# A change to a kernel

A Trainium2 kernel in raw Bass. Each change is traced through the code before it is run; then its result is given, and at the end why.

## The inputs

The reference program's inputs, by name, type and shape:

~~~text
x: float32 [50000, 128]
src: int32 [25000]
dst: int32 [25000]
edge_attr_9: float32 [25000, 9]
edge_type_16: int32 [25000]
edge_type_8: int32 [25000]
L0_gnn_weight: float32 [8, 128, 128]
L0_gnn_root: float32 [128, 128]
L0_gnn_bias: float32 [128]
L1_gnn_self_weight: float32 [128, 128]
L1_gnn_bases: float32 [2, 128, 128]
L1_gnn_base_weights: float32 [16, 2]
L2_gnn_w0: float32 [32, 1, 32]
L2_gnn_w1: float32 [32, 1, 32]
L2_gnn_w2: float32 [32, 1, 32]
L2_gnn_w3: float32 [32, 1, 32]
L2_gnn_w4: float32 [32, 1, 32]
L3_gnn_W_msg: float32 [128, 128]
L3_gnn_b_msg: float32 [128]
L3_gnn_W_att: float32 [256, 1]
L3_gnn_b_att: float32 [1]
L3_gnn_W_ih: float32 [384, 128]
L3_gnn_b_ih: float32 [384]
L3_gnn_W_hh: float32 [384, 128]
L3_gnn_b_hh: float32 [384]
L3_gnn_gamma: float32 [128]
L3_gnn_beta: float32 [128]
~~~

## The kernel

This version passes the check below. Parts that the changes do not touch are left out, as marked.

~~~python
import math
from contextlib import ExitStack
import numpy as np
import concourse.bass as bass
from concourse import mybir
from concourse.alu_op_type import AluOpType as ALU
F32 = mybir.dt.float32
I32 = mybir.dt.int32
ACT = mybir.ActivationFunctionType
AX_X = mybir.AxisListType.X
P = 128
N_NODES, D = 50000, 128
N_EDGES = 25000
J = 4
GROUP = J * P
GROUPS = -(-N_NODES // GROUP)
ROWS = GROUPS * GROUP
ITERS = -(-N_EDGES // GROUP)
TILES = ITERS * J
EDGES = TILES * P
# ... lines 21 to 25 left out
R0, R1, R2 = 8, 2, 9
N_TYPE16 = 16
PB = 512
# ... lines 29 to 74 left out
                out[p, 4 + j, 1:] = w121[i, j, :] * n1
    return out
NODE_TILES = ROWS // P
NT = 2 * J
LAST = ITERS - 1
# ... lines 80 to 85 stand in the diff
    full = spherical_constants()
    out = np.zeros((P, 7), np.float32)
    for p in range(P):
        if p < 32:
            assert all(abs(full[p, 1 + j, 1 + k]) < 1e-9 for j in range(3) for k in range(3) if j != k)
# ... lines 91 to 101 left out
class Step:
    def __init__(self, value, par, half):
        self.value, self.par, self.half = value, par, half
    def plus(self, n):
        return Step(self.value + n, (self.par + n) % 2, self.half + (self.par + n) // 2)
    def at_least(self, n):
        return not isinstance(self.value, int) or self.value >= n
def number(n):
    return Step(n, n % 2, n // 2)
def build(nc, x, src, dst, dst_next, dst_flat, type8_flat, attr, type16, type8, w_rel, root, bias, self_w, bases, base_w,
          w0, w1, w2, w3, w4, w_msg, b_msg, w_att, b_att, w_ihT, b_ih, w_hhT, b_hh, gamma, beta,
          sph, sph_cols, out):
    with ExitStack() as ctx:
# ... lines 115 to 117 left out
        def sems(*names):
            new = [nc.alloc_semaphore(name=n) for n in names]
            phase_sems.extend(new)
            return new
# ... lines 122 to 127 left out
        newT = table("newT", D, ROWS)
        passed = ctx.enter_context(nc.semaphore("passed"))
        def wait_apart(eng, sem, value):
            eng.wait_ge(sem, value)
            eng.sem_inc(passed, 1)
        def first(it):
            return isinstance(it, int) and it == 0
        ident = sb("ident", P, P)
# ... lines 136 to 140 left out
        wide = sb("wide", P, EDGES)
        dst_row = wide[:].bitcast(I32)
        dump_f = sb("dump_f", P, 1)
        repeat = sb("repeat", P, TILES)
        coef = sb("coef", P, TILES * R2)
        w_all = sb("w_all", P, R2 * P)
        b_row = sb("b_row", P, D)
        gx_flat, gd_flat = sb("gx", P, 2 * J * W), sb("gd", P, 2 * J * W)
        gx, gd = (t[:, 0:2 * J * D].rearrange("p (a j d) -> p a j d", a=2, j=J) for t in (gx_flat, gd_flat))
        hs = sb("hs", P, 2, J, D)
        hd = sb("hd", P, J, D)
        hT = sb("hT", P, GROUP)
        aT = sb("aT", P, GROUP)
        prod = sb("prod", P, 2, R2 * D)
        msg = sb("msg", P, J, D)
        comb = sb("comb", P, J, D)
        stats = sb("stats", P, 2 * J, 6)
        mv = sb("mv", P, 2 * J, 2)
        rstd, shift = sb("rstd", P, 2 * J), sb("shift", P, 2 * J)
# ... lines 160 to 245 stand in the diff
                    dve.bn_aggr(mv[:, 0, :], coef[:, 0:GROUPS * 6]).then_inc(v_s, 1)
                    dve.wait_ge(v_s, 1)
                    dve.tensor_scalar(std[:, 0:1], mv[:, 0, 1:2], EPS, None, ALU.add).then_inc(v_s, 1)
                    dve.wait_ge(sd_s, 1)
                    dve.reciprocal(rstd[:, 0:1], std[:, 0:1]).then_inc(v_s, 1)
                    dve.wait_ge(v_s, 3)
                    dve.tensor_tensor(gb[:, 2:3], rstd[:, 0:1], gb[:, 0:1], ALU.mult).then_inc(v_s, 1)
                    dve.wait_ge(v_s, 4)
                    dve.scalar_tensor_tensor(out=shift[:, 0:1], in0=mv[:, 0, 0:1], scalar=-1.0,
# ... lines 255 to 271 stand in the diff
            @block.sync
            def _(sp):
                sp.dma_start(src_i[:], src).then_inc(ld, 16)
                sp.dma_start(dst_i[:], dst).then_inc(ld, 16)
                sp.dma_start(b_row[:], bias.broadcast_to([P, D])).then_inc(ld, 16)
                sp.wait_ge(ld, 48)
            @block.gpsimd
            def _(pool):
                pool.memset(ident[:], 0.0).then_inc(const, 1)
                pool.wait_ge(const, 1)
                pool.affine_select(out=ident[:], in_=ident[:], compare_op=ALU.not_equal, fill=1.0,
                                   base=0, pattern=[[-1, P]], channel_multiplier=1).then_inc(const, 1)
            @block.vector
            def _(dve):
                dve.wait_ge(ld, 48)
                dve.tensor_copy(dst_f[:], dst_i[:]).then_inc(conv, 1)
                dve.wait_ge(conv, 1)
# ... lines 289 to 295 left out
        ld, const, step, picked, pe_done = sems("plan_ld", "plan_const", "plan_step", "plan_pick", "plan_pe")
        with nc.Block() as block:
# ... lines 298 to 316 left out
            def _(sp):
                ends_dram = dst_flat.rearrange("a (c p q) -> p c (a q)", c=2, p=HALF)[:, :, P - 1:P]
                with nc.allow_non_contiguous_dma(reason="one word for each edge tile"):
                    sp.dma_start(ends_i, ends_dram.rearrange("p c q -> p (c q)")).then_inc(ld, 16)
                sp.dma_start(next_i, dst_next).then_inc(ld, 16)
                sp.dma_start(by_edge_i, dst_flat.rearrange("a (c p q) -> p c (a q)", c=2, p=HALF)).then_inc(ld, 16)
                sp.wait_ge(ld, 48)
# ... lines 324 to 376 left out
            def _(pe):
# ... lines 378 to 381 left out
                for c in range(2):
                    mm = pe.matmul(psum[:, 1, c * HALF:(c + 1) * HALF], ones[0:HALF, :], diag[c],
# ... lines 384 to 388 left out
                for w in range(2):
                    for c in range(2):
                        mm = pe.matmul(psum[:, 3 + w, 0:NODE_TILES], by_edge[:, c * P:(c + 1) * P],
# ... lines 392 to 394 left out
        def sorted_program(own):
# ... lines 396 to 399 left out
            x1, x2, x3 = table("x1_w", ROWS, W), table("x2_w", ROWS, W), table("x3_w", ROWS, W)
            nx, nh = own_sb("nx", P, 2, NT, W), own_sb("nh", P, NT, D)
            gxw, gdw = (t[:].rearrange("p (a j d) -> p a j d", a=2, j=J) for t in (gx_flat, gd_flat))
            xb = gd[:].rearrange("p a j d -> p (a j) d")
            nhT = own_sb("nhT", P, 2, GROUP)
            res = own_sb("res", P, 2, NT, W)
            newT_now = res[:].rearrange("p a j d -> p a (j d)")[:, :, 0:NT * P]
            sel = own_sb("sel", P, 2, 2 * J, P)
            masked = own_sb("masked", P, R0, GROUP)
# ... lines 409 to 411 left out
            for q in "eno":
                st_of[q], mv_of[q] = own_sb(q + "_st", P, 2, NT, 6), own_sb(q + "_mv", P, 2, NT, 2)
                sd_of[q] = own_sb(q + "_sd", P, 2, NT)
                if q == "o":
                    rs_of[q], sh_of[q] = res[:, :, :, D], res[:, :, :, D + 1]
                else:
                    rs_of[q], sh_of[q] = own_sb(q + "_rs", P, 2, NT), own_sb(q + "_sh", P, 2, NT)
# ... lines 419 to 425 stand in the diff
                key = wide[:, 512:512 + TILES]
# ... lines 427 to 436 stand in the diff
                    sp.wait_ge(step, 4)
                    for c in range(2):
                        at = P + c * HALF * P
                        sp.dma_start(key_pad[:, at:at + HALF * P].rearrange("a (p q) -> p (a q)", q=P),
                                     flipped[:, c * P:(c + 1) * P]).then_inc(st, 16)
                    sp.wait_ge(st, 64)
                    def load(it, a):
                        sp.dma_start(rows[a], key_pad[:, bass.ds(it * GROUP, 6 * P)]
                                     .broadcast_to([P, 6 * P])).then_inc((k0, k1)[a], 16)
                    load(0, 0)
                    load(1, 1)
                    with sp.Fori(1, ITERS // 2) as m:
                        for a in range(2):
                            sp.wait_ge(dn, m * 2 + (a - 1))
# ... lines 451 to 456 stand in the diff
                    for c in range(2):
                        mm = pe.transpose(psum[0:HALF, 0, c * P:(c + 1) * P], key[:, c * HALF:(c + 1) * HALF],
                                          ident[:])
                    mm.then_inc(tr_s, 1)
                @block.vector
                def _(dve):
                    dve.memset(none, -1.0).then_inc(step, 1)
                    dve.wait_ge(ld, 16)
                    dve.tensor_copy(invcnt[:], kind_i).then_inc(step, 1)
                    dve.wait_ge(step, 2)
                    dve.scalar_tensor_tensor(out=key, in0=dst_f[:], scalar=float(R0), in1=invcnt[:],
                                             op0=ALU.mult, op1=ALU.add).then_inc(step, 1)
                    dve.wait_ge(tr_s, 1)
                    dve.tensor_copy(flipped, psum[0:HALF, 0, 0:2 * P]).then_inc(step, 1)
# ... lines 471 to 477 stand in the diff
                        dve.tensor_reduce(invcnt[:, bass.ds(it * J, J)], equal, AX_X, ALU.add).then_inc(dn, 1)
                        dve.wait_ge(dn, it + 1)
                    with dve.Fori(0, ITERS // 2) as m:
                        for a in range(2):
                            body(m * 2 + a, m, a)
                    body(ITERS - 1, ITERS // 2, 0)
# ... lines 484 to 496 left out
            def has(i, ahead):
                return not isinstance(i.value, int) or i.value + ahead <= LAST
# ... lines 499 to 514 left out
            def sums(pe, i, c, windows, bank, node_w):
                for j in range(J):
# ... lines 517 to 519 left out
                    for w in range(2):
                        mm = pe.matmul(o, sel[:, c, 2 * j + w, :],
                                       messages[:, bass.ds(windows[c * J + j] * D + w * D, D)],
                                       start=node_w is None and w == 0, stop=w == 1)
                return mm
            def fused(name, kind, x_in, x_out, weights, node_weight=None):
                dense = kind == 0 or kind == 1
                names = ["w", "ga0", "ga1", "nl0", "nl1", "st0", "st1", "kl0", "kl1", "index",
                         "e_stat", "e_mv", "e_var", "e_std", "e_rs", "e_sh",
# ... lines 529 to 535 stand in the diff
                n_w = len(weights) + (node_weight is not None)
                xin_w = D if kind == 0 else W
                gx_, nx_ = gxw[:, :, :, 0:xin_w], nx[:, :, :, 0:xin_w]
                row_tile = lambda tab, i: tab[bass.ds(i.value * (NT * P), NT * P), :].rearrange(
                    "(j p) d -> p j d", p=P)
                def stats_half(dve, which, n, q, tiles):
                    a = q.par
                    for k in range(n):
                        dve.bn_stats(st_of[which][:, a, k, :], tiles(k)).then_inc(s[which + "_stat"], 1)
# ... lines 545 to 551 left out
                def root_half(act, which, n, q):
                    act.wait_ge(s[which + "_var"], q.value + 1)
                    act.activation(sd_of[which][:, q.par, 0:n], sd_of[which][:, q.par, 0:n],
                                   ACT.Sqrt).then_inc(s[which + "_std"], 1)
                def scale_half(dve, which, n, q):
# ... lines 557 to 586 left out
                def sp_program(sp):
# ... lines 588 to 605 left out
                    def body(i):
                        if has(i, 3):
                            load_kinds(i.plus(3))
                        if has(i, 2):
                            load_nodes(i.plus(2))
                        sp.wait_ge(s["o_sh"], i.value + 1)
                        sp.dma_start(row_tile(x_out, i), res[:, i.par]).then_inc(st[i.par], 16)
                    steps(body)(sp)
                    sp.wait_ge(st[0], 16 * (LAST // 2 + 1))
                    sp.wait_ge(st[1], 16 * ((LAST + 1) // 2))
                def act_program(act):
                    def edge_relu(e):
# ... lines 618 to 621 left out
                            act.wait_ge(ga[a], e.half * 16 * J + 16 * J)
                        if e.at_least(2):
                            act.wait_ge(s["etr"], e.value - 1)
                        for k in range(J):
                            rs, sh = ((e_rs[:, a, k:k + 1], e_sh[:, a, k:k + 1]) if kind == 0 else
# ... lines 627 to 634 stand in the diff
                            if kind == 0:
                                act.activation(messages[:, bass.ds(t * D, D)], psum[:, 1, k * D:(k + 1) * D],
                                               ACT.Copy, scale=invcnt[:, bass.ds(t, 1)]).then_inc(s["msg"], 1)
                            elif kind == 1:
                                if k == 0 and e.at_least(1):
                                    act.wait_ge(s["msg"], e.value * J)
                                act.activation(prod[:, 0, k * D:(k + 1) * D],
                                               psum[:, 1, k * D:(k + 1) * D],
                                               ACT.Copy, scale=coef[:, bass.ds(t * R1, 1)]).then_inc(s["part"], 1)
                            else:
                                act.wait_ge(s["emm"], t + 1)
                                if k >= 2 or e.at_least(1):
                                    act.wait_ge(s["msg"], t - 1)
                                act.activation(product(k % 2)[:, :, 4], psum[:, (1, 4)[k % 2], 0:D], ACT.Copy,
                                               scale=coef[:, bass.ds(t * R2, 1)]).then_inc(s["part"], 1)
                    def node_relu(i):
# ... lines 651 to 656 left out
                        for k in range(NT):
                            rs, sh = ((n_rs[:, i.par, k:k + 1], n_sh[:, i.par, k:k + 1]) if kind == 0 else
                                      (nx_[:, i.par, k, D:D + 1], nx_[:, i.par, k, D + 1:D + 2]))
                            act.activation(nh[:, k, :], nx_[:, i.par, k, 0:D], ACT.Relu, bias=sh,
                                           scale=rs).then_inc(s["nh"], 1)
                    def node_evacuate(i, c):
                        act.wait_ge(s["ntr"], i.value * 2 + (c + 1))
                        if i.at_least(1):
                            act.wait_ge(s["ndone"], i.value * 2 + (c - 1))
                        act.activation(nhT[:, c, :], psum[:, 3 + c, :], ACT.Copy).then_inc(s["nev"], 1)
                    def next_relus(i):
                        if kind == 0:
                            if has(i, 3):
                                root_half(act, "e", J, i.plus(3))
                            if has(i, 1):
                                root_half(act, "n", NT, i.plus(1))
                        if has(i, 3):
# ... lines 674 to 695 stand in the diff
                def product(half):
# ... lines 697 to 702 stand in the diff
                        if kind == 0:
                            dve.wait_ge(kl[e.par], e.half * 16 + 16)
                            for r in range(R0):
                                dve.scalar_tensor_tensor(out=masked[:, r, :], in0=kinds[:, e.par, :],
                                                         scalar=float(r), in1=psum[:, 0, :], op0=ALU.is_equal,
                                                         op1=ALU.mult).then_inc(s["emask"], 1)
                        else:
                            dve.tensor_copy(hT[:], psum[:, 0, :]).then_inc(s["eev"], 1)
                    def edge_messages(e):
# ... lines 712 to 740 left out
                            dve.tensor_reduce(out, z, AX_X, ALU.add).then_inc(s["msg"], 1)
                    def residual(i, c):
# ... lines 743 to 751 left out
                        dve.tensor_tensor(res[:, i.par, c * J:(c + 1) * J, 0:D],
                                          psum[:, 5 + c, :].rearrange("p (j d) -> p j d", j=J),
                                          base, ALU.add).then_inc(s["res"], 1)
                    def next_stats(i):
# ... lines 756 to 759 left out
                        if has(i, 1):
                            q = i.plus(1)
                            dve.wait_ge(nl[q.par], q.half * 16 + 16)
                            stats_half(dve, "n", NT, q, lambda k: nx_[:, q.par, k, :])
                    def next_scales(i):
                        if has(i, 3):
                            scale_half(dve, "e", J, i.plus(3))
                        if has(i, 1):
                            scale_half(dve, "n", NT, i.plus(1))
# ... lines 769 to 776 stand in the diff
                            stats_half(dve, "e", J, e, lambda k: gx_[:, e.par, k, :])
                            scale_half(dve, "e", J, e)
                        bring_hT(e)
                        if kind != 0:
                            edge_messages(e)
# ... lines 782 to 807 stand in the diff
                    def edge_transpose(e):
                        if e.at_least(1):
# ... lines 810 to 834 stand in the diff
                            else:
                                if k >= 2 or e.at_least(1):
                                    pe.wait_ge(s["msg"], e.value * J + (k - 1))
                                pe.matmul(psum[:, (1, 4)[k % 2], 0:D], h, w_all[:, 0:D], start=True, stop=True)
                                mm = pe.matmul(psum[:, 2 + k % 2, C_W1:C_END], h, w_all[:, C_W1:C_END],
                                               start=True, stop=True)
                            mm.then_inc(s["emm"], 1)
                    def node_transpose(i, c):
                        if i.at_least(1):
                            pe.wait_ge(s["nev"], i.value * 2 + (c - 1))
                        for k in range(J):
                            pe.wait_ge(s["nh"], i.value * NT + (c * J + k + 1))
                            mm = pe.transpose(psum[:, 3 + c, k * P:(k + 1) * P], nh[:, c * J + k, :], ident[:])
                        mm.then_inc(s["ntr"], 1)
                    def node_sums(i, c, windows):
                        ready(pe, s["msg"], s["sel"], i, c)
                        if dense:
                            pe.wait_ge(s["nev"], i.value * 2 + (c + 1))
# ... lines 853 to 878 stand in the diff
                    block.gpsimd(pool_program)
                    block.scalar(act_program)
                    block.vector(dve_program)
                    block.tensor(pe_program)
                end_phase()
            def gated_layer(x_in):
                names = ["w", "bias", "sums", "ga0", "ga1", "nl0", "nl1", "st0", "st1", "index", "eh", "etr", "eev", "emm",
                         "dot", "att", "sig", "part", "msg", "sel", "nh", "ntr", "nev", "agg", "base", "atr",
                         "aT", "gate", "t1", "t2", "n", "d", "dz", "new", "res"]
                s = dict(zip(names, sems(*[f"s3_{n}" for n in names])))
                ga, nl, st = ([s[f"{q}{a}"] for a in range(2)] for q in ("ga", "nl", "st"))
# ... lines 890 to 897 left out
                BANK_R, BANK_Z, BANK_NH, BANK_NI = (2, 4), (3, 5), 6, 7
# ... lines 899 to 915 left out
                    def body(i):
                        if has(i, 4):
                            gather(i.plus(4))
# ... lines 919 to 929 left out
                    def body(i):
                        if has(i, 2):
                            load_nodes(i.plus(2))
                        sp.wait_ge(s["new"], i.value * 2 + 2)
                        sp.dma_start(newT[:, bass.ds(i.value * (NT * P), NT * P)],
                                     newT_now[:, i.par]).then_inc(st[i.par], 16)
# ... lines 936 to 954 left out
                    def edge_messages(e):
                        act.wait_ge(s["part"], e.value + 1)
                        act.wait_ge(s["sig"], e.value + 1)
                        for k in range(J):
                            act.activation(messages[:, bass.ds((e.value * J + k) * D, D)],
                                           prod[:, 0, k * D:(k + 1) * D], ACT.Copy,
                                           scale=att_s[:, e.par, 2, k:k + 1]).then_inc(s["msg"], 1)
# ... lines 962 to 1043 left out
                    def bring_hT(e):
                        dve.wait_ge(s["etr"], e.value + 1)
                        if e.at_least(1):
                            dve.wait_ge(s["emm"], e.value)
                        dve.tensor_copy(hT[:], psum[:, 0, :]).then_inc(s["eev"], 1)
# ... lines 1049 to 1088 left out
                    dve.tensor_tensor(bvec[:, 6:8], bvec[:, 0:2], bvec[:, 3:5], ALU.add).then_inc(s["bias"], 1)
# ... lines 1090 to 1118 left out
                def pe_program(pe):
                    def edge_transpose(e):
                        for k in range(J):
                            pe.wait_ge(s["eh"], e.value * 2 * J + (k + 1))
                            mm = pe.transpose(psum[:, 0, k * P:(k + 1) * P], hs[:, e.par, k, :], ident[:])
                        mm.then_inc(s["etr"], 1)
                    def edge_products(e):
                        pe.wait_ge(s["eev"], e.value + 1)
                        for k in range(J):
                            mm = pe.matmul(psum[:, 1, k * D:(k + 1) * D], hT[:, k * P:(k + 1) * P],
                                           w_all[:, 0:D], start=True, stop=True)
                        mm.then_inc(s["emm"], 1)
                    def half(i, c, windows):
# ... lines 1132 to 1134 left out
                        for k in range(J):
                            pe.wait_ge(s["nh"], i.value * NT + (c * J + k + 1))
                            mm = pe.transpose(psum[:, BANK_Z[c], k * P:(k + 1) * P], nh[:, c * J + k, :], ident[:])
# ... lines 1138 to 1150 left out
                        for k in range(J):
                            mm = pe.transpose(psum[:, 0, k * P:(k + 1) * P], summed[:, k * P:(k + 1) * P], ident[:])
# ... lines 1153 to 1168 left out
                    def body(i):
                        windows = load_windows(i, mybir.EngineType.PE)
                        half(i, 0, windows)
                        half(i, 1, windows)
                        if has(i, 3):
                            edge_transpose(i.plus(3))
                    steps(body)(pe)
                with nc.Block() as block:
                    block.sync(sp_program)
                    block.gpsimd(pool_program)
                    block.scalar(act_program)
                    block.vector(dve_program)
                    block.tensor(pe_program)
# ... lines 1182 to 1188 stand in the diff
            pairs = spherical_pairs()
            with nc.Block() as block:
                spread = prod[:, 0, 0:5 * 32].rearrange("p (k w) -> p k w", k=5)
                sph_s = prod[:, 1, 0:R2 * 4].rearrange("p (m c) -> p m c", m=R2)
                cols_s = prod[:, 1, 64:71]
                at3 = coef[:].rearrange("p (t m) -> p t m", m=R2)
                mix3 = mix[:].rearrange("p (t c) -> p t c", c=9)
                @block.sync
                def _(sp):
                    sp.dma_start(prod[:, 1, 0:R2 * 4], sph.rearrange("p m c -> p (m c)")).then_inc(ld, 16)
                    sp.dma_start(cols_s, sph_cols).then_inc(ld, 16)
                    sp.dma_start(coef[:], attr).then_inc(ld, 16)
# ... lines 1201 to 1239 left out
        def general(own):
            before = sb("before", P, P, keep=own)
            onehot = sb("onehot", P, TILES, R0, keep=own)
            same = sb("same", P, J, P, keep=own)
            x1, x2, x3 = table("x1", ROWS, D), table("x2", ROWS, D), table("x3", ROWS, D)
            agg, counts = table("agg", ROWS, D), table("counts", ROWS, R0)
            ld, const, step, rep = sems("gen_ld", "gen_const", "gen_step", "gen_rep")
            with nc.Block() as block:
                @block.sync
                def _(sp):
                    sp.dma_start(dst_row[:], dst_flat.broadcast_to([P, EDGES])).then_inc(ld, 16)
                    sp.dma_start(coef[:, 0:TILES].bitcast(I32), type8).then_inc(ld, 16)
                    sp.dma_start(w_all[:, 0:R0 * P].rearrange("p (r o) -> p r o", r=R0),
                                 w_rel.rearrange("r i o -> i r o")).then_inc(ld, 16)
                    sp.wait_ge(ld, 48)
                @block.gpsimd
                def _(pool):
                    pool.memset(before[:], 1.0).then_inc(const, 1)
                    pool.iota(dump_f[:], [[0, 1]], base=DUMP, channel_multiplier=1,
                              allow_small_or_imprecise_dtypes=True).then_inc(const, 1)
                    pool.wait_ge(const, 2)
                    pool.affine_select(out=before[:], in_=before[:], compare_op=ALU.is_gt, fill=0.0,
                                       base=0, pattern=[[-1, P]], channel_multiplier=1).then_inc(const, 1)
# ... lines 1263 to 1294 left out
                def _(dve):
                    dve.memset(gx[:], 0.0).then_inc(zs, 1)
# ... lines 1297 to 1328 left out
                def _(pe):
                    with pe.Fori(0, ITERS) as it:
                        for k in range(J):
                            pe.wait_ge(eq_s, it * J + (k + 1))
                            pe.matmul(psum[:, 0, k * R0:(k + 1) * R0], same[:, k, :],
                                      onehot[:, bass.ds(it * J + k, 1), :].rearrange("p a r -> p (a r)"),
                                      start=True, stop=True).then_inc(pe_s, 1)
# ... lines 1336 to 1369 left out
                    def body(it, pair, a):
                        dve.wait_ge((cg0, cg1)[a], pair * (16 * J) + 16 * J)
                        dve.tensor_copy(cnt[:, bass.ds(it * (J * R0), J * R0)].rearrange("p (j r) -> p j r", j=J),
                                        gx[:, a, :, 0:R0]).then_inc(cc, 1)
# ... lines 1374 to 1669 left out
                def _(sp):
                    sp.dma_start(w_all[:, 0:D], w_msg).then_inc(ld3, 16)
                    sp.dma_start(w_all[:, D:2 * D], b_msg.broadcast_to([P, D])).then_inc(ld3, 16)
                    sp.dma_start(w_all[:, 2 * D:4 * D], w_att.broadcast_to([P, 2 * D])).then_inc(ld3, 16)
                    sp.dma_start(w_all[:, 4 * D:4 * D + 1], b_att.broadcast_to([P, 1])).then_inc(ld3, 16)
                    sp.wait_ge(ld3, 64)
# ... lines 1676 to 1830 left out
~~~

## The check

Each version is built for the chip and then run in the instruction-level simulator with its race detector on. The run must end, and the outputs must be finite and agree with the reference within bounds. A version can fail by a data race, a semaphore race, a deadlock, NaN or inf, wrong values, a read of memory that it has not written, or a refusal by the build. The simulator fills memory that was never written with NaN and refuses most reads of bytes that still belong to an earlier tile.

## Change 1, to the kernel above

~~~diff
--- before.py
+++ after.py
@@ -80,6 +80,8 @@
 assert NODE_TILES == NT * ITERS and TILES % 2 == 0
 HALF = TILES // 2
 BAD_MAX = 1 << 23
+SLOTS = 7
+assert ITERS % SLOTS == 0 and 2 * SLOTS * NT * P <= EDGES
 W = D + 2
 C_W1, C_W3, C_W4, C_END = 128, 160, 256, 352
 def spherical_columns():
@@ -160,86 +162,93 @@
         std = sb("std", P, 2 * J)
         att = sb("att", P, 3, J)
         psum = ctx.enter_context(nc.psum_tensor("psum", [P, 8, PB], F32))
+        def pick_coefficients(eng, done, kind, types, picked):
+            acc = coef[:, 0:TILES * R1].rearrange("p (t b) -> p t b", b=R1)
+            eng.memset(coef[:, 0:TILES * R1], 0.0).then_inc(done, 1)
+            eng.wait_ge(done, 1)
+            n = 1
+            for r in range(N_TYPE16):
+                for b in range(R1):
+                    w = types[:, r * R1 + b:r * R1 + b + 1]
+                    eng.tensor_scalar(picked[:, :, b], kind, float(r), w, ALU.is_equal, ALU.mult).then_inc(done, 1)
+                n += R1
+                eng.wait_ge(done, n)
+                for b in range(R1):
+                    eng.tensor_tensor(acc[:, :, b], acc[:, :, b], picked[:, :, b], ALU.add).then_inc(done, 1)
+                n += R1
+                eng.wait_ge(done, n)
         def basis_coefficients(name, picked):
             ld1, c1 = sems(name + "_ld", name + "_step")
             with nc.Block() as block:
-                kind, acc = repeat[:].bitcast(I32), coef[:, 0:TILES * R1].rearrange("p (t b) -> p t b", b=R1)
-                bw = prod[:, 0, 0:N_TYPE16 * R1]
+                kind, types = repeat[:].bitcast(I32), prod[:, 0, 0:N_TYPE16 * R1]
                 @block.sync
                 def _(sp):
                     sp.dma_start(kind, type16).then_inc(ld1, 16)
-                    sp.dma_start(bw, base_w.broadcast_to([P, N_TYPE16 * R1])).then_inc(ld1, 16)
+                    sp.dma_start(types, base_w.broadcast_to([P, N_TYPE16 * R1])).then_inc(ld1, 16)
                     sp.dma_start(w_all[:, 0:R1 * D].rearrange("p (b o) -> p b o", b=R1),
                                  bases.rearrange("b i o -> i b o")).then_inc(ld1, 16)
                     sp.wait_ge(ld1, 48)
                 @block.vector
                 def _(dve):
                     dve.wait_ge(ld1, 48)
-                    dve.memset(coef[:, 0:TILES * R1], 0.0).then_inc(c1, 1)
-                    dve.wait_ge(c1, 1)
-                    n = 1
-                    for r in range(N_TYPE16):
-                        for b in range(R1):
-                            w = bw[:, r * R1 + b:r * R1 + b + 1]
-                            dve.tensor_scalar(picked[:, :, b], kind, float(r), w, ALU.is_equal,
-                                              ALU.mult).then_inc(c1, 1)
-                        n += R1
-                        dve.wait_ge(c1, n)
-                        for b in range(R1):
-                            dve.tensor_tensor(acc[:, :, b], acc[:, :, b], picked[:, :, b], ALU.add).then_inc(c1, 1)
-                        n += R1
-                        dve.wait_ge(c1, n)
+                    pick_coefficients(dve, c1, kind, types, picked)
             end_phase()
         gate_w = sb("gate_w", P, 6 * D)
         wi, wh = gate_w[:, 0:3 * D], gate_w[:, 3 * D:6 * D]
         bvec = att[:].rearrange("p a b -> p (a b)")
         bn_st = coef[:, 0:GROUPS * 6].rearrange("p (g c) -> p g c", c=6)
         def last_phase(name, x3):
-            (f_ld, v_s, sd_s, ld0, ld1_, st0, st1, y_s, tr_s, res_s) = sems(
-                *[f"{name}_{n}" for n in ("ld", "v", "sd", "ld0", "ld1", "st0", "st1", "y", "tr", "res")])
-            loaded, stored = (ld0, ld1_), (st0, st1)
+            (f_ld, v_s, sd_s, y_s, tr_s, res_s, *dma) = sems(
+                *[f"{name}_{n}" for n in ("ld", "v", "sd", "y", "tr", "res")],
+                *[f"{name}_{n}{a}" for n in ("ld", "st") for a in range(SLOTS)])
+            loaded, stored = dma[:SLOTS], dma[SLOTS:]
             gb = att[:].rearrange("p a b -> p (a b)")
+            step_w = NT * P
+            slot = [wide[:, 2 * a * step_w:2 * (a + 1) * step_w] for a in range(SLOTS)]
+            rows = [t[:, 0:step_w] for t in slot]
+            updT = [t[:, step_w:2 * step_w] for t in slot]
+            row_tile = lambda tab, g: tab[bass.ds(g * step_w, step_w), 0:D].rearrange(
+                "(j p) d -> p j d", p=P)
+            banks = lambda a: psum[:, 2 * (a % 3):2 * (a % 3) + 2, :]
+            def laps(engine, body):
+                for a in range(SLOTS):
+                    body(a, a, 0)
+                with engine.Fori(1, ITERS // SLOTS) as lap:
+                    for a in range(SLOTS):
+                        body(lap * SLOTS + a, a, lap)
             with nc.Block() as block:
                 @block.sync
                 def _(sp):
                     sp.dma_start(gb[:, 0:1], gamma).then_inc(f_ld, 16)
                     sp.dma_start(gb[:, 1:2], beta).then_inc(f_ld, 16)
-                    sp.sem_inc(res_s, 2)
-                    with sp.Fori(0, GROUPS // 2) as it:
-                        for a in range(2):
-                            g = it * 2 + a
-                            sp.wait_ge(res_s, g + 1)
-                            sp.dma_start(gx[:, a], x3[bass.ds(g * GROUP, GROUP), 0:D]
-                                         .rearrange("(j p) d -> p j d", p=P)).then_inc(loaded[a], 16)
-                            sp.dma_start(gd[:, a].rearrange("p j d -> p (j d)"),
-                                         newT[:, bass.ds(g * GROUP, GROUP)]).then_inc(loaded[a], 16)
+                    def load(g, a, lap):
+                        if not first(lap):
+                            sp.wait_ge(stored[a], lap * 16)
+                        sp.dma_start(updT[a], newT[:, bass.ds(g * step_w, step_w)]).then_inc(loaded[a], 16)
+                        sp.dma_start(rows[a].rearrange("p (j d) -> p j d", d=D), row_tile(x3, g)
+                                     ).then_inc(loaded[a], 16)
+                    laps(sp, load)
                 @block.scalar
                 def _(act):
                     act.wait_ge(v_s, 2)
                     act.activation(std[:, 0:1], std[:, 0:1], ACT.Sqrt).then_inc(sd_s, 1)
                     act.wait_ge(v_s, 5)
-                    with act.Fori(0, GROUPS // 2) as it:
-                        for a in range(2):
-                            g = it * 2 + a
-                            act.wait_ge(loaded[a], it * 32 + 32)
-                            act.activation(hs[:, a].rearrange("p j d -> p (j d)"),
-                                           gd[:, a].rearrange("p j d -> p (j d)"), ACT.Identity,
-                                           bias=gb[:, 3:4], scale=gb[:, 2:3]).then_inc(y_s, 1)
-                            act.wait_ge(res_s, g + 3)
-                            act.dma_start(out[bass.ds(g * GROUP, GROUP), :].rearrange("(j p) d -> p j d", p=P),
-                                          comb[:] if a else msg[:]).then_inc(stored[a], 16)
-                    for q in stored:
-                        act.wait_ge(q, 16 * (GROUPS // 2))
+                    def scaled(g, a, lap):
+                        act.wait_ge(loaded[a], lap * 32 + 32)
+                        act.activation(updT[a], updT[a], ACT.Identity, bias=gb[:, 3:4], scale=gb[:, 2:3]
+                                       ).then_inc(y_s, 1)
+                    laps(act, scaled)
                 @block.tensor
                 def _(pe):
-                    with pe.Fori(0, GROUPS // 2) as it:
-                        for a in range(2):
-                            g = it * 2 + a
-                            pe.wait_ge(y_s, g + 1)
-                            pe.wait_ge(res_s, g + 1)
-                            for k in range(J):
-                                mm = pe.transpose(psum[:, a, k * P:(k + 1) * P], hs[:, a, k, :], ident[:])
-                            mm.then_inc(tr_s, 1)
+                    def flip(g, a, lap):
+                        pe.wait_ge(y_s, g + 1)
+                        if not first(lap) or a >= 3:
+                            pe.wait_ge(res_s, g if a == 0 else g - 2)
+                        for k in range(NT):
+                            mm = pe.transpose(banks(a)[:, k // J, k % J * P:(k % J + 1) * P],
+                                              updT[a][:, k * P:(k + 1) * P], ident[:])
+                        mm.then_inc(tr_s, 1)
+                    laps(pe, flip)
                 @block.vector
                 def _(dve):
                     dve.wait_ge(f_ld, 32)
@@ -255,17 +264,21 @@
                                              in1=gb[:, 2:3], op0=ALU.mult, op1=ALU.mult).then_inc(f_ld, 1)
                     dve.wait_ge(f_ld, 33)
                     dve.tensor_tensor(gb[:, 3:4], gb[:, 1:2], shift[:, 0:1], ALU.add).then_inc(v_s, 1)
-                    def body(it):
-                        for a in range(2):
-                            g = it * 2 + a
-                            dve.wait_ge(tr_s, g + 1)
-                            if not first(it):
-                                dve.wait_ge(stored[a], it * 16)
-                            dve.tensor_tensor((comb if a else msg)[:].rearrange("p j d -> p (j d)"), psum[:, a, :],
-                                              gx[:, a].rearrange("p j d -> p (j d)"), ALU.add).then_inc(res_s, 1)
-                    body(0)
-                    with dve.Fori(1, GROUPS // 2) as it:
-                        body(it)
+                    def add(g, a, lap):
+                        dve.wait_ge(loaded[a], lap * 32 + 32)
+                        dve.wait_ge(tr_s, g + 1)
+                        dve.tensor_tensor(rows[a], banks(a).rearrange("p b q -> p (b q)"), rows[a],
+                                          ALU.add).then_inc(res_s, 1)
+                    laps(dve, add)
+                @block.gpsimd
+                def _(pool):
+                    def store(g, a, lap):
+                        wait_apart(pool, res_s, g + 1)
+                        pool.dma_start(row_tile(out, g), rows[a].rearrange("p (j d) -> p j d", d=D)
+                                       ).then_inc(stored[a], 16)
+                    laps(pool, store)
+                    for q in stored:
+                        pool.wait_ge(q, 16 * (ITERS // SLOTS))
             end_phase()
         ld, const, conv = sems("set_ld", "set_const", "set_conv")
         with nc.Block() as block:
@@ -419,7 +432,7 @@
             e_rs, e_sh, n_rs, n_sh = rs_of["e"], sh_of["e"], rs_of["n"], sh_of["n"]
             mix = masked[:].rearrange("p r q -> p (r q)")[:, 0:TILES * 9]
             att_s = own_sb("att_s", P, 2, 3, J)
-            ld, st, step, tr_s, cnt_s, k0, k1, dn = sems("key_ld", "key_st", "key_step", "key_tr", "key_cnt",
+            ld, ld16, coef_s, st, step, tr_s, cnt_s, k0, k1, dn = sems("key_ld", "key_ld16", "key_coef", "key_st", "key_step", "key_tr", "key_cnt",
                                                          "key_k0", "key_k1", "key_dn")
             with nc.Block() as block:
                 kind_i = wide[:, 0:TILES].bitcast(I32)
@@ -427,10 +440,14 @@
                 flipped = wide[0:HALF, 1024:1024 + 2 * P]
                 rows = [wide[:, 2048 + 1024 * a:2048 + 1024 * a + 6 * P] for a in range(2)]
                 equal = wide[:, 4096:4096 + J * 3 * P].rearrange("p (j q) -> p j q", j=J)
+                kind16, types, picked = (wide[:, 8704:8704 + TILES].bitcast(I32), wide[:, 9216:9216 + N_TYPE16 * R1],
+                                         wide[:, 9728:9728 + TILES * R1].rearrange("p (t b) -> p t b", b=R1))
                 none = wide[0:1, 8192:8192 + P]
                 @block.sync
                 def _(sp):
                     sp.dma_start(kind_i, type8).then_inc(ld, 16)
+                    sp.dma_start(kind16, type16).then_inc(ld16, 16)
+                    sp.dma_start(types, base_w.broadcast_to([P, N_TYPE16 * R1])).then_inc(ld16, 16)
                     sp.wait_ge(step, 1)
                     sp.dma_start(key_pad[:, 0:P], none).then_inc(st, 16)
                     sp.dma_start(key_pad[:, P + EDGES:2 * P + EDGES], none).then_inc(st, 16)
@@ -451,6 +468,10 @@
                             load(m * 2 + a, a)
                     sp.wait_ge(dn, ITERS - 2)
                     load(ITERS - 1, 0)
+                @block.gpsimd
+                def _(pool):
+                    pool.wait_ge(ld16, 32)
+                    pick_coefficients(pool, coef_s, kind16, types, picked)
                 @block.tensor
                 def _(pe):
                     pe.wait_ge(step, 3)
@@ -471,7 +492,7 @@
                     def body(it, half, a):
                         dve.wait_ge((k0, k1)[a], half * 16 + 16)
                         for k in range(J):
-                            ins = dve.tensor_scalar(equal[:, k, :], rows[a][:, k * P:(k + 3) * P],
+                            dve.tensor_scalar(equal[:, k, :], rows[a][:, k * P:(k + 3) * P],
                                                     key[:, bass.ds(it * J + k, 1)], None,
                                                     ALU.is_equal).then_inc(cnt_s, 1)
                         dve.wait_ge(cnt_s, it * J + J)
@@ -529,7 +550,7 @@
                          "n_stat", "n_mv", "n_var", "n_std", "n_rs", "n_sh",
                          "o_stat", "o_mv", "o_var", "o_std", "o_rs", "o_sh",
                          "eh", "etr", "eev", "emask", "emm", "part", "msg", "nh", "ntr", "nev", "sel",
-                         "ndone", "res", "xb", "mul"]
+                         "ndone", "res", "xb", "mul", "zero"]
                 s = dict(zip(names, sems(*[f"{name}_{n}" for n in names])))
                 ga, nl, st, kl = ([s[f"{q}{a}"] for a in range(2)] for q in ("ga", "nl", "st", "kl"))
                 node_w = w_all[:, R0 * P:(R0 + 1) * P]
@@ -627,8 +648,8 @@
                                       (gx_[:, a, k, D:D + 1], gx_[:, a, k, D + 1:D + 2]))
                             act.activation(hs[:, a, k, :], gx_[:, a, k, 0:D], ACT.Relu, bias=sh,
                                            scale=rs).then_inc(s["eh"], 1)
-                    def edge_messages(e):
-                        for k in range(J):
+                    def edge_messages(e, tiles=range(J)):
+                        for k in tiles:
                             t = e.value * J + k
                             if kind in (0, 1) and k == 0:
                                 act.wait_ge(s["emm"], e.value * J + J)
@@ -674,22 +695,39 @@
                             edge_relu(i.plus(3))
                         if dense and has(i, 1):
                             node_relu(i.plus(1))
+                    def edge_evacuate(e):
+                        if kind == 2:
+                            act.wait_ge(s["etr"], e.value + 1)
+                            if e.at_least(1):
+                                act.wait_ge(s["emm"], e.value * J)
+                            act.activation(hT[:], psum[:, 0, :], ACT.Copy).then_inc(s["eev"], 1)
                     for e in (number(0), number(1)):
                         if kind == 0:
                             root_half(act, "e", J, e)
                         edge_relu(e)
+                        edge_evacuate(e)
                         edge_messages(e)
                     next_relus(number(-1))
+                    edge_evacuate(number(2))
                     def body(i):
                         if dense:
                             node_evacuate(i, 0)
                             node_evacuate(i, 1)
+                        if kind == 2:
+                            if has(i, 2):
+                                edge_messages(i.plus(2), (0, 1))
+                            next_relus(i)
+                            if has(i, 2):
+                                edge_messages(i.plus(2), (2, 3))
+                            if has(i, 3):
+                                edge_evacuate(i.plus(3))
+                            if i.at_least(1):
+                                root_half(act, "o", NT, i.plus(-1))
+                            return
                         if i.at_least(1):
                             root_half(act, "o", NT, i.plus(-1))
-                        if kind != 0 and has(i, 2):
-                            edge_messages(i.plus(2))
                         next_relus(i)
-                        if kind == 0 and has(i, 2):
+                        if has(i, 2):
                             edge_messages(i.plus(2))
                     steps(body)(act)
                     root_half(act, "o", NT, number(LAST))
@@ -697,6 +735,8 @@
                     return prod[:, half, 0:5 * D].rearrange("p (o c) -> p o c", c=5)
                 def dve_program(dve):
                     def bring_hT(e):
+                        if kind == 2:
+                            return
                         dve.wait_ge(s["etr"], e.value + 1)
                         if e.at_least(1):
                             dve.wait_ge(s["emm"], e.value * J)
@@ -769,8 +809,8 @@
                     if n_w:
                         dve.wait_ge(s["w"], 16 * n_w)
                     if kind == 2:
-                        dve.memset(prod[:], 0.0).then_inc(s["eev"], 1)
-                        dve.wait_ge(s["eev"], 1)
+                        dve.memset(prod[:], 0.0).then_inc(s["zero"], 1)
+                        dve.wait_ge(s["zero"], 1)
                     for e in (number(0), number(1)):
                         if kind == 0:
                             dve.wait_ge(ga[e.par], 16 * J)
@@ -782,26 +822,36 @@
                     if kind == 0:
                         next_stats(number(-1))
                         next_scales(number(-1))
+                    else:
+                        bring_hT(number(2))
                     for c in range(2):
                         selections(dve, s["sel"], s["ndone"], number(0), c)
+                    def result_stats(i):
+                        wait_apart(dve, s["res"], i.value * 2 + 2)
+                        stats_half(dve, "o", NT, i, lambda k: res[:, i.par, k, 0:D])
                     def body(i):
-                        if has(i, 2):
+                        if kind == 2 and has(i, 2):
+                            edge_messages(i.plus(2))
+                        if kind == 0 and has(i, 2):
                             bring_hT(i.plus(2))
+                        if i.at_least(1):
+                            result_stats(i.plus(-1))
                         if kind == 0:
                             next_stats(i)
-                        elif has(i, 2):
-                            edge_messages(i.plus(2))
+                        if i.at_least(1):
+                            scale_half(dve, "o", NT, i.plus(-1))
                         if kind == 0:
                             next_scales(i)
-                        if i.at_least(1):
-                            scale_half(dve, "o", NT, i.plus(-1))
+                        if kind == 1 and has(i, 3):
+                            bring_hT(i.plus(3))
                         for c in range(2):
                             residual(i, c)
                             if has(i, 1):
                                 selections(dve, s["sel"], s["ndone"], i.plus(1), c)
-                        wait_apart(dve, s["res"], i.value * 2 + 2)
-                        stats_half(dve, "o", NT, i, lambda k: res[:, i.par, k, 0:D])
+                            if kind == 1 and c == 0 and has(i, 2):
+                                edge_messages(i.plus(2))
                     steps(body)(dve)
+                    result_stats(number(LAST))
                     scale_half(dve, "o", NT, number(LAST))
                     dve.wait_ge(s["o_sh"], ITERS)
                 def pe_program(pe):
@@ -810,25 +860,27 @@
                             if kind == 0:
                                 pe.wait_ge(s["emask"], e.value * R0)
                             else:
-                                pe.wait_ge(s["eev"], e.value + eev_first)
+                                pe.wait_ge(s["eev"], e.value)
                         for k in range(J):
                             pe.wait_ge(s["eh"], e.value * J + (k + 1))
                             mm = pe.transpose(psum[:, 0, k * P:(k + 1) * P], hs[:, e.par, k, :], ident[:])
                         mm.then_inc(s["etr"], 1)
-                    def edge_products(e):
+                    def edge_products(e, tiles=range(J)):
                         if kind != 2 and e.at_least(1):
                             pe.wait_ge(s["msg"], e.value * J)
-                        if kind != 0:
-                            pe.wait_ge(s["eev"], e.value + (1 + eev_first))
-                        for k in range(J):
+                        if kind == 0:
+                            for r in range(R0):
+                                pe.wait_ge(s["emask"], e.value * R0 + (r + 1))
+                                for k in range(J):
+                                    mm = pe.matmul(psum[:, 1, k * D:(k + 1) * D], masked[:, r, k * P:(k + 1) * P],
+                                                   w_all[:, r * P:(r + 1) * P], start=r == k == 0,
+                                                   stop=(r, k) == (R0 - 1, J - 1))
+                            mm.then_inc(s["emm"], J)
+                            return
+                        pe.wait_ge(s["eev"], e.value + 1)
+                        for k in tiles:
                             h = hT[:, k * P:(k + 1) * P]
-                            if kind == 0:
-                                for r in range(R0):
-                                    if k == 0:
-                                        pe.wait_ge(s["emask"], e.value * R0 + (r + 1))
-                                    mm = pe.matmul(psum[:, 1, k * D:(k + 1) * D], masked[:, r, k * P:(k + 1) * P],
-                                                   w_all[:, r * P:(r + 1) * P], start=r == 0, stop=r == R0 - 1)
-                            elif kind == 1:
+                            if kind == 1:
                                 for b in range(R1):
                                     mm = pe.matmul(psum[:, 1 + b, k * D:(k + 1) * D], h,
                                                    w_all[:, b * D:(b + 1) * D], start=True, stop=True)
@@ -853,26 +905,30 @@
                         if i.at_least(1):
                             pe.wait_ge(s["res"], i.value * 2 + (c - 1))
                         sums(pe, i, c, windows, 5 + c, node_w if dense else None).then_inc(s["ndone"], 1)
-                    def next_transposes(i):
-                        if has(i, 3):
-                            edge_transpose(i.plus(3))
+                    def node_transposes(i):
                         if dense and has(i, 1):
                             node_transpose(i.plus(1), 0)
                             node_transpose(i.plus(1), 1)
-                    eev_first = 1 if kind == 2 else 0
                     if n_w:
                         pe.wait_ge(s["w"], 16 * n_w)
                     for e in (number(0), number(1)):
                         edge_transpose(e)
                         edge_products(e)
-                    next_transposes(number(-1))
+                    edge_transpose(number(2))
+                    node_transposes(number(-1))
                     def body(i):
                         windows = load_windows(i, mybir.EngineType.PE)
+                        if kind == 2 and has(i, 2):
+                            edge_products(i.plus(2), (0, 1))
                         node_sums(i, 0, windows)
                         if has(i, 2):
-                            edge_products(i.plus(2))
+                            edge_products(i.plus(2), (2, 3) if kind == 2 else range(J))
+                        if kind != 0 and has(i, 3):
+                            edge_transpose(i.plus(3))
                         node_sums(i, 1, windows)
-                        next_transposes(i)
+                        if kind == 0 and has(i, 3):
+                            edge_transpose(i.plus(3))
+                        node_transposes(i)
                     steps(body)(pe)
                 with nc.Block() as block:
                     block.sync(sp_program)
@@ -1182,7 +1238,6 @@
                 end_phase()
             fused("s0", 0, x, x1, [(w_all[:, 0:R0 * P].rearrange("p (r o) -> p r o", r=R0),
                                     w_rel.rearrange("r i o -> i r o"))], root)
-            basis_coefficients("s1c", masked[:, 0, 0:TILES * R1].rearrange("p (t b) -> p t b", b=R1))
             fused("s1", 1, x1, x2, [(w_all[:, 0:R1 * D].rearrange("p (b o) -> p b o", b=R1),
                                      bases.rearrange("b i o -> i b o"))], self_w)
             ld, step, acc = sems("s2_ld", "s2_step", "s2_acc")
~~~

### Trace

1. Hunks in order.
 - Constants: `SLOTS = 7` and an assert.
 - `pick_coefficients` is factored out: `coef[:, 0:392]`, `types`, `picked`, one semaphore.
 - `last_phase` becomes a ring of 7 slots in `wide`, with PSUM bank pairs 0-1, 2-3, 4-5, semaphores `loaded`/`stored` per slot, and stores moved to the gpsimd queue.
 - Key phase: two loads and a gpsimd program writing `coef` from `wide`; `ins =` is dropped.
 - `fused` ACT side: new semaphore `zero`; `edge_messages` takes tiles; `edge_evacuate` copies bank 0 to `hT` for kind 2; body reordered.
 - `fused` DVE side: `bring_hT` returns for kind 2, the `prod` memset increments `zero`, result stats move one trip later.
 - `fused` PE side: kind 0 loop turned inside out, `eev_first` gone, products split in halves.
 - The call of `basis_coefficients("s1c", ...)` goes.

2. Constants. ITERS = ceil(25000/512) = 49, and 49 % 7 = 0. 2*7*8*128 = 14336 <= 25088. Both asserts hold.

3. `last_phase` slots. `load` waits `stored[a] >= lap*16`. Two DMAs give 32 a lap, and ACT and DVE wait `lap*32 + 32`. Can the next lap's increments meet an old wait? A lap-1 load follows the lap-0 store, which follows `res_s`, which follows DVE's own wait, then `tr_s`, `y_s` and ACT's wait. Ordered. At the end each slot has 7 stores, 112 = 16*(49//7).

4. `last_phase` banks. g=3 reuses banks 0-1 from g=0 and waits `res_s >= 1`. g=7 (a=0) reuses banks 0-1 from g=6 and waits 7. g=8 (a=1) reuses 2-3 from g=4, needs 5, waits 6. g=10 reuses 0-1 from g=7, needs 8, waits 8. g=48 (a=6) reuses 0-1 from g=45, needs 46, waits 46. DVE's add has one PSUM input and one SBUF input, which is legal. The gpsimd store touches only SBUF and DRAM. ACT's wait `v_s >= 5` still guards `gb`.

5. Key phase. In `wide`, `kind16` is 8704-8900, `types` 9216-9248, `picked` 9728-10120. The neighbours are `none` at 8192-8320 and `equal` ending at 5632, so nothing overlaps. Gpsimd waits `ld16 >= 32`, both loads. Counts run 1, 3, 5, ..., 65, each waited, so `picked` is never rewritten before it is added. No operand is in PSUM. Lines 484 to 496 are left out; among printed lines nothing else touches `coef` before s1. `fused` loads the s1 weights itself, so the removed phase's `w_all` load is not missed.

6. Kind 0 products. Bank 1 gets `start` only at r = k = 0. The Trainium skill's PSUM page says such a matmul clears the written bits of the whole 2 KiB bank over the quadrants written, and later matmuls without it overwrite where the bit is clear. At r=0, k=1..3 therefore overwrite and r>=1 adds. `emm` rises by 4 on the last matmul; consumers wait `e.value * J + J` or multiples of J, so the totals agree.

7. Kind 1 order. In trip i DVE runs `bring_hT(i+3)`, waiting `etr >= i+4` and `emm >= 4(i+3)`. PE reaches `edge_transpose(i+3)` after `edge_products(i+2)`, which needs `eev >= i+3` and `msg >= 4(i+2)`, both from trip i-1. `node_sums(i, 0)` needs `res >= 2i-1`, also from trip i-1. No cycle appears.

8. Kind 2 order. In trip i ACT does tiles (0, 1), relus, tiles (2, 3), then `edge_evacuate(i+3)`, then `root_half` for i-1. DVE does messages, stats, then `scale_half(i-1)`, which needs that root. The evacuation needs PE's `edge_transpose(i+3)`, which lies behind `node_sums(i, 0)` and products (2, 3), needing only `res >= 2i-1` and messages DVE already issued. No deadlock. `hT` is rewritten only after `emm >= 4e`.

9. The kind 2 memset. DVE runs `dve.memset(prod[:], 0.0).then_inc(s["zero"], 1)` and then waits `zero` itself. ACT writes into the same bytes: `act.activation(product(k % 2)[:, :, 4], ...)`, with `product(half)` being `prod[:, half, 0:5 * D]`. What orders ACT's first write after the memset? At e=0, k=0, `t` = 0: ACT waits `emm >= 1`; the `msg` wait is skipped because `k >= 2 or e.at_least(1)` is false.

10. Who gives `emm` = 1? PE, after `pe.wait_ge(s["eev"], e.value + 1)`, that is 1. In the old code the memset itself gave `eev` its first 1, PE waited for 2 (`1 + eev_first`), and the second came from DVE's `bring_hT` behind the memset. Now `eev` comes from ACT's `edge_evacuate(0)`, which waits `etr >= 1`. `etr` comes from PE's transposes, which wait `eh`, given by ACT's `edge_relu(0)`, which waits the gathers `ga`. PE also waits `w`, a DMA semaphore, if `n_w` is not 0. The chain is gather, ACT, PE, ACT, PE, ACT: DVE is nowhere in it.

11. Can another wait bring DVE in? PE's `msg` wait in `edge_products` is also skipped for e=0, k=0 and 1. `root_half` before the loop is under `kind == 0`. Relu scale and bias for kind 2 come from gathered columns D and D+1. Lines 618 to 621 are unchanged, so they cannot name the new `zero`. The only printed wait on `zero` is DVE's. So for k=0 and k=1 ACT's writes of `prod[:, 0]` and `prod[:, 1]`, every fifth word, have no order against the memset. Timing may keep the values right, but nothing orders the two. Big-picture page of the Trainium skill: engines are independent and synchronise only through semaphores.

12. Later kind 2 trips: k >= 2 or e >= 1 waits `msg`, which DVE increments after its `zero` wait, so the exposure is confined to the first two tiles.

13. Weighing. The ring, the key phase and the kind 0 accumulation close. The write/write pair on `prod` in the s2 layer is unordered on every schedule, and a race detector should name it before any value is compared. The forecast is a data race between DVE's memset and ACT's first coefficient-scaled copies.

Verdict before the run: it fails with a data race (chance of passing: 7 in 100).

### Result

The version failed with a data race.

~~~text
RaceCondition: Single-core race (core 0)
WRITE(prod) without proper synchronization with prior op WRITE(prod) which is DVE instruction #4658, but this WRITE is only synchronized with DVE instructions through #4657.
Prior Instruction I-8054 : DVE Memset out=[dt.float32@prod_set:[[2304, 128], [1, 2304]]] mode=Const constant=0  update:S[s2_zero]++1
Current Instruction I-7755 : ACT Activation wait:S[s2_emm]>=1 out=[dt.float32@prod_set+4:[[2304, 128], [5, 128]]] in=[dt.float32@psum_set+512:[[4096, 128], [1, 128]], 0, dt.float32@coef_set:[[1764, 128], [1, 1]], 0] func=ActivationFunctionType.Copy  update:S[s2_part]++1
~~~

## Trying a fix

Steps 9 to 11 found it: DVE #4658, I-8054, is the memset giving s2_zero 1, and ACT's I-7755, waiting s2_emm >= 1, is known only through #4657. ACT needs `zero` before its first write of each `prod` half; the skipped `msg` branch is that place.

~~~diff
--- before.py
+++ after.py
@@ -667,4 +667,6 @@
                                 if k >= 2 or e.at_least(1):
                                     act.wait_ge(s["msg"], t - 1)
+                                else:
+                                    act.wait_ge(s["zero"], 1)
                                 act.activation(product(k % 2)[:, :, 4], psum[:, (1, 4)[k % 2], 0:D], ACT.Copy,
                                                scale=coef[:, bass.ds(t * R2, 1)]).then_inc(s["part"], 1)
~~~

Tiles 0 and 1 of the s2 layer now wait for the memset's own increment, and later tiles wait for `msg`, which follows it on DVE. The memset needs at most the weight loads, so no cycle forms, and `zero` rises only once. The risk is a fault hidden behind the stop: later s2 trips, the gated layer or the new seven-slot last phase, whose counts close in the printed lines. Chance of passing: 85 in 100.

The patched version passed the check.

The run bears out the cause: with ACT waiting on `zero`, the race is gone and no later fault shows in the simulator; the patched version was not run on a chip. The patch cures the fault. The wait at k=1 repeats what ACT's program order gives after k=0. It gives up only the overlap of the memset with ACT's first write. A PE wait on `zero` before its first product would also do, carried by `emm`.

## Why change 1 failed

The rule, from the Trainium skill's overview of the architecture, is that engines synchronise only through semaphores. In the kernel before the change the memset gave `eev` its first count, and PE waited for 2, supplied by DVE's `bring_hT`. So `emm` implied the memset, and ACT needed no wait of its own.

On a chip a late memset would zero products already written; timing may usually hide this (not run).

The trace in hindsight. The forecast was right. Steps 9 to 11 decided it. The message confirms the pair, ACT's wait and the step of 5. It names tile 0 only; tile 1 is not named.

Step 8's "needing only" lists too few waits: PE also waits `sel` and `eev`, given in the trip before, and `eh`, given by the relus that ACT runs before the evacuation, so its conclusion stands. The bank reuse, the slot totals (112), the picking counts (65) and the offsets in `wide` hold.

Steps 5 and 11 touch left-out lines, and step 11 infers rightly that they cannot name the new semaphore. The patched version, which adds only waits on `zero`, settles for the simulator the closures of steps 3 to 8.

To carry over. When a change moves to another engine or another semaphore the increments that ordered an initial memset, follow each first-trip reader or writer of the cleared buffer back through its waits and see whether the memset is still among its predecessors.
